# A change to a kernel

A Trainium2 kernel in Tile for eight cores. Each change is traced through the code before it is run; then its result is given, and at the end why.

## The inputs

From the reference program:

~~~python
kernel_name = 'mk_decoder_preln_d1_seqx_r2_537330'
~~~

The reference program's inputs, by name, type and shape, before any split over the cores:

~~~text
x: bfloat16 [4, 1024, 1024]
ctx_1024: bfloat16 [4, 1024, 512]
L0_attn_Wa: bfloat16 [64, 1024]
L0_attn_ba: bfloat16 [64]
L0_attn_Wb: bfloat16 [64, 1024]
L0_attn_bb: bfloat16 [64]
L0_attn_Wout: bfloat16 [1024, 64]
L0_attn_bout: bfloat16 [1024]
L0_xattn_Wq: bfloat16 [128, 512]
L0_xattn_bq: bfloat16 [128]
L0_xattn_Wk: bfloat16 [128, 512]
L0_xattn_bk: bfloat16 [128]
L0_ffn_factors: bfloat16 [8, 1024, 1024]
L0_ffn_bias: bfloat16 [1024]
~~~

## The kernel

This version passes the check below.

~~~python
import concourse.bass as bass
import concourse.tile as tile
from concourse import mybir
from concourse.libnrt import (
    PhysicalAddress,
    get_dma_mask_from_physical,
    logical_to_physical_core_id,
)
ACT = mybir.ActivationFunctionType
ALU = mybir.AluOpType
AX = mybir.AxisListType
ET = mybir.EngineType
BF = mybir.dt.bfloat16
F32 = mybir.dt.float32
EPS = 1e-5
GROUPS = [list(range(8))]
def input_shard_spec():
    return {
        "x": (("core_a", "core_b"), "hbm", None),
        "ctx_1024": (("core_a", "core_b"), "hbm", None),
        "L0_ffn_factors": (None, ("core_a", "core_b", "hbm"), None),
    }
def _route(arm, to_rank):
    lg = arm.logical
    base = lg - lg % 8
    phys = logical_to_physical_core_id(base + to_rank, arm.node_id_4, trn_type="TRN2")
    pa = PhysicalAddress.from_phys(phys, node_id=arm.node_id_4)
    mask = get_dma_mask_from_physical(arm.pa.phys, phys)
    return pa, mask
PROGRAM = (
    "xs0:D wkT wqT wkE:D xp0:P wqE:D cT1 xm_0:P cT0 xn0:P cE1:A xs1:D cE0:A xT0 xs3:D xp1:P k xE0:A "
    "xm_1:P y1:P xn1:D q kE:A xs2:D xp3:P xT1 qE:A ks:P wabT xE1:A xn3:D xm_3:P e20 wabE:D xp2:P xT3 "
    "y3:P e00 xn2:D xE3:A e30 m00:D xT2 xm_2:P m30:D e31 xE2:A e01 y2:P m31:D g0 m01:D g1 mc3:D y0:D "
    "th0:A ex30:A m20:D woT0 sc0:D th1:A woT1 wp11:P ex31:A e21 mc0:D e11 sc1:D ex01:A e10 zz3:P "
    "m21:D ex00:A hs:P m11:D woE0:A pr3:P woE1:A mc2:D zz0:D ex20:A m10:D wp12:P aT3 pr0:D ex21:A "
    "s20:D aT0 wp13:P aE3:A zz2:D x10 mc1:D aE0:D ex11:A wp14:P pr2:D ws0 ex10:A pS0:D as3:P zz1:P "
    "as0:P pr1:D aT2 pP0:P s21:D wE0:A aT1 wp15:P aE2:A pM0:D x11 pN10:D wp16:P pN00:A aE1:D pT10 "
    "as2:P pT00 pS1:D pE10:A x1t wp17:P pE00:A xa000 as1:P pS3:D pP1:P xa001 W:P pM1:D pP3:P pN01:D "
    "pN11:A xa011 pM3:D qA0:D pN03:A pT11 pT01 pE11:A xa010 pE01:A pN13:A pT03 qS0:D xa101 pE03:D "
    "qP0:P xa110 qM0:D qN00:A qN10:D xa111 qT00 qT10 qE00:D xa100 qE10:D ff01 qA1:D qS1:D ff00 qP1:P "
    "ev01:D qM1:D os01:P qN01:D qN11:A qT01 ev00:D qT11 pT13 qE11:A qE01:D x12 os00:P pE13:A ff10 "
    "pS2:D pP2:P ff11 ev10:D pM2:D os10:P pN12:A pN02:A x13 ev11:D os11:P pT02 xa311 pE02:D xa300 "
    "xa301 pT12 qA3:D xa310 pE12:D xa211 qS3:D xa201 qP3:P qM3:D xa200 qN03:D qN13:A qT13 qA2:D qT03 "
    "xa210 qE03:A qE13:D fq300 qS2:D fq310 eq300:D qP2:P oq300:P qM2:D fq301 eq310:D qN02:A oq310:P "
    "qN12:A fq311 eq301:D oq301:P qT02 eq311:D qT12 qE02:A oq311:P qE12:D fq210 fq200 eq210:D "
    "oq210:P fq211 eq200:D oq200:P fq201 eq211:D oq211:P eq201:D oq201:P "
).split()
BANKS = {
    "X00": 5, "X01": 0, "X10": 3, "X11": 2, "X20": 1, "X21": 0, "X30": 5, "X31": 7,
    "Y0": 4, "Y1": 7, "aT0": 3, "aT1": 7, "aT2": 4, "aT3": 7, "cT0": 3, "cT1": 2,
    "e00": 3, "e01": 7, "e10": 6, "e11": 2, "e20": 1, "e21": 4, "e30": 4, "e31": 6,
    "g0": 0, "g1": 2, "k": 5, "pT00": 1, "pT01": 1, "pT02": 4, "pT03": 4, "pT10": 6,
    "pT11": 6, "pT12": 6, "pT13": 6, "q": 6, "qT00": 6, "qT01": 7, "qT02": 4, "qT03": 2,
    "qT10": 1, "qT11": 4, "qT12": 6, "qT13": 3, "wabT": 0, "wkT": 0, "woT0": 5, "woT1": 0,
    "wqT": 1, "ws0": 1, "xT0": 4, "xT1": 7, "xT2": 5, "xT3": 2,
}
def kernel(tc: tile.TileContext, ins: dict, outs: list) -> None:
    nc = tc.nc
    PE, DVE, AC, GP, SP = nc.tensor, nc.vector, nc.scalar, nc.gpsimd, nc.sync
    out = outs[0]
    pid = nc.partition_id()
    half = pid % 2
    ohalf = (pid + 1) % 2
    is0 = pid == 0
    x = ins["x"][0]
    ctx = ins["ctx_1024"][0]
    fac = ins["L0_ffn_factors"]
    with (
        tc.sbuf_pool(name="const", bufs=1) as cp,
        tc.sbuf_pool(name="work", bufs=2) as wp,
        tc.sbuf_pool(name="small", bufs=8) as sp,
        tc.psum_pool(name="ps", bufs=1) as pp,
    ):
        xt = cp.tile([128, 4, 1024], BF, name="xt")
        obuf = xt
        ctxn = cp.tile([128, 4, 512], BF, name="ctxn")
        fact = [cp.tile([128, 2, 1024], BF, name=f"fact{i}") for i in range(4)]
        wab = cp.tile([128, 1024], BF, name="wab")
        wout = cp.tile([128, 8, 64], BF, name="wout")
        wqk = cp.tile([128, 2, 512], BF, name="wqk")
        bab = cp.tile([128, 1], BF, name="bab")
        bqk = cp.tile([128, 2], BF, name="bqk")
        woutT = cp.tile([65, 1024], BF, name="woutT")
        biasb = cp.tile([128, 1024], BF, name="biasb")
        ident = cp.tile([128, 128], BF, name="ident")
        wabT = cp.tile([128, 8, 128], BF, name="wabT")
        wqkT = [cp.tile([128, 4, 128], BF, name=f"wqkT{i}") for i in range(2)]
        ctxT = [cp.tile([128, 4, 256], BF, name=f"ctxT{i}") for i in range(2)]
        qT = cp.tile([128, 512], BF, name="qT")
        kT = [cp.tile([128, 512], BF, name=f"kT{i}") for i in range(2)]
        xnT = [cp.tile([128, 8, 256], BF, name=f"xnT{i}") for i in range(2)]
        yt = cp.tile([128, 4, 1024], BF, name="yt")
        ab = [cp.tile([128, 256], F32, name=f"ab{i}") for i in range(2)]
        hloc = cp.tile([64, 512], F32, name="hloc")
        hfix = cp.tile([64, 1], F32, name="hfix")
        hsend = cp.tile([64, 2], F32, name="hsend")
        h0 = cp.tile([64, 1], F32, name="h0")
        hsA = cp.tile([65, 128], BF, name="hsA")
        hsB = cp.tile([65, 384], BF, name="hsB")
        atO = cp.tile([128, 4, 8, 128], BF, name="atO")
        atP = cp.tile([128, 4, 8, 128], BF, name="atP")
        wsum = cp.tile([128, 1024], BF, name="wsum")
        wfull = cp.tile([128, 8192], BF, name="wfull")
        recv = cp.tile([128, 4, 2, 7, 512], BF, name="recv")
        mhalf = cp.tile([128, 1], F32, name="mhalf")
        mone = cp.tile([128, 1], F32, name="mone")
        warm = cp.tile([128, 1], F32, name="warm")
        zeros = cp.tile([128, 512], BF, name="zeros")
        DVE.memset(warm[:], 0.0)
        AC.activation(warm[:], warm[:], ACT.Exp)
        GP.memset(zeros[:], 0.0)
        SP.dma_start(out=xt[:, 0, :], in_=x[0:128, :])
        SP.dma_start(out=wqk[:, 1, :], in_=ins["L0_xattn_Wk"][:, :])
        SP.dma_start(out=wqk[:, 0, :], in_=ins["L0_xattn_Wq"][:, :])
        SP.dma_start(out=ctxn[:], in_=ctx.rearrange("(t p) c -> p t c", p=128))
        SP.dma_start(out=xt[:, 1, :], in_=x[128:256, :])
        SP.dma_start(out=xt[:, 2, :], in_=x[256:384, :])
        SP.dma_start(out=xt[:, 3, :], in_=x[384:512, :])
        SP.dma_start(out=wab[0:64, :], in_=ins["L0_attn_Wa"][:, :])
        SP.dma_start(out=wab[64:128, :], in_=ins["L0_attn_Wb"][:, :])
        GP.memset(ident[:], 0.0)
        GP.affine_select(out=ident[:], in_=ident[:], compare_op=ALU.not_equal, fill=1.0,
                         base=0, pattern=[[-1, 128]], channel_multiplier=1)
        GP.memset(mhalf[:], -0.5)
        GP.memset(mone[:], -1.0)
        DVE.memset(hsend[:], 0.0)
        DVE.memset(hsA[64:65, :], 1.0)
        DVE.memset(hsB[64:65, :], 1.0)
        with nc.allow_non_contiguous_dma(reason="bias columns"):
            SP.dma_start(out=bqk[:, 1:2], in_=ins["L0_xattn_bk"].rearrange("(p o) -> p o", o=1))
            SP.dma_start(out=bqk[:, 0:1], in_=ins["L0_xattn_bq"].rearrange("(p o) -> p o", o=1))
            SP.dma_start(out=bab[0:64, :], in_=ins["L0_attn_ba"].rearrange("(p o) -> p o", o=1))
            SP.dma_start(out=bab[64:128, :], in_=ins["L0_attn_bb"].rearrange("(p o) -> p o", o=1))
        SP.dma_start(out=wout[:], in_=ins["L0_attn_Wout"].rearrange("(t p) s -> p t s", p=128))
        SP.dma_start(out=woutT[64:65, :], in_=ins["L0_attn_bout"].rearrange("(o d) -> o d", o=1))
        fac_v = fac.rearrange("r p e -> p r e")
        def after(dma, ins_):
            tc.add_manual_dep(dma.ins if hasattr(dma, "ins") else dma, ins_.ins.name if hasattr(ins_, "ins") else ins_.name,
                              mybir.DependencyInfo(mybir.DependencyClass.Sync, mybir.DependencyReason.DATA), reason="late load")
        def late_loads(r, ins_):
            after(SP.dma_start(out=fact[r][:], in_=fac_v[:, 2 * r:2 * r + 2, :]), ins_)
        with tc.collective(
            replica_groups=GROUPS,
            shared_outs=[h0[:], kT[1][:], atP[:], wfull[:], recv[:]],
            sems=17,
        ) as cc, tc.manual_schedule(engines={ET.PE, ET.DVE, ET.Activation, ET.Pool}):
            s_h, s_k, s_w = cc.sems[0], cc.sems[1], cc.sems[2]
            s_at = cc.sems[3:5]
            s_o = cc.sems[5:17]
            def pair_send(sem, pick):
                for arm in tc.SwitchCoreId([ET.Pool], n=512):
                    r = arm.logical % 8
                    pa, mask = _route(arm, r ^ 1)
                    dst, src = pick(r % 2)
                    cc.remote_dma(dst, src, remote_sem=sem, pid=pa.pnc,
                                  routing_id=pa.rid, dma_engine_mask=mask)
            def small(name, n=1):
                return sp.tile([128, n], F32, name=name)
            def bank(key, shape, dt):
                return pp.tile(shape, dt, name=f"B{BANKS[key]}")
            eng_of = {"A": AC, "D": DVE, "P": GP}
            def copy(e, dst, src):
                if e == "A":
                    return AC.copy(out=dst, in_=src)
                return DVE.tensor_copy(dst, src)
            V = {}
            O = {}
            def ln(key):
                return V.setdefault(key, {})
            def bn(d, c, src):
                if c == 0:
                    d["st"] = sp.tile([128, 2, 6], F32, name="st")
                DVE.bn_stats(d["st"][:, c, :], src)
            def bn_end(d, scale=None):
                d["mv"], d["ve"], d["rs"], d["nm"] = small("mv", 2), small("ve"), small("rs"), small("nm")
                DVE.bn_aggr(d["mv"][:], d["st"][:].rearrange("p a b -> p (a b)"))
                if scale is None:
                    DVE.tensor_scalar(d["ve"][:], d["mv"][:, 1:2], EPS, None, op0=ALU.add)
                else:
                    DVE.tensor_scalar(d["ve"][:], d["mv"][:, 1:2], EPS, scale, op0=ALU.add, op1=ALU.mult)
            def rstd(d):
                GP.tensor_tensor(d["rs"][:], d["ve"][:], mhalf[:], op=ALU.pow)
            def transposes(key, src, n):
                p = V["ps", key] = bank(key, [128, n, 128], BF)
                for b in range(n):
                    PE.transpose(p[:, b, :], src[:, b * 128:(b + 1) * 128], ident[:])
            def xs(j, e):
                d = ln(("x", j))
                if e == "A":
                    sx = d["sx"] = small("sx", 2)
                    junk = wp.tile([128, 1024], BF, name="ex")
                    AC.activation(junk[:], xt[:, j, :], ACT.Identity, accum_out=sx[:, 0:1])
                    AC.activation(junk[:], xt[:, j, :], ACT.Square, accum_out=sx[:, 1:2])
                    return
                for c in range(2):
                    bn(d, c, xt[:, j, c * 512:(c + 1) * 512])
                bn_end(d)
            def xp(j, e):
                d = ln(("x", j))
                if "sx" in d:
                    d["mv"], d["ve"], d["rs"], d["nm"], d["ms"] = small("mv", 2), small("ve"), small("rs"), small("nm"), small("ms")
                    GP.tensor_scalar(d["mv"][:, 0:1], d["sx"][:, 0:1], 1.0 / 1024, 0.0, op0=ALU.mult, op1=ALU.add)
                    GP.tensor_scalar(d["ms"][:], d["mv"][:, 0:1], d["mv"][:, 0:1], -EPS, op0=ALU.mult, op1=ALU.add)
                    GP.tensor_scalar(d["ve"][:], d["sx"][:, 1:2], 1.0 / 1024, d["ms"][:], op0=ALU.mult, op1=ALU.subtract)
                rstd(d)
            def xm_(j, e):
                d = ln(("x", j))
                d["r1"] = small("r1")
                GP.tensor_scalar(d["nm"][:], d["mv"][:, 0:1], -1.0, d["rs"][:], op0=ALU.mult, op1=ALU.mult)
                GP.tensor_scalar(d["r1"][:], d["rs"][:], 1.0, 0.0, op0=ALU.add, op1=ALU.add)
            def xn(j, e):
                d = ln(("x", j))
                xn_ = d["xn"] = wp.tile([128, 1024], BF, name="xn")
                if e == "P":
                    GP.tensor_scalar(xn_[:], xt[:, j, :], d["rs"][:], d["nm"][:], op0=ALU.mult, op1=ALU.add)
                else:
                    DVE.tensor_scalar(xn_[:], xt[:, j, :], d["mv"][:, 0:1], d["rs"][:], op0=ALU.subtract, op1=ALU.mult)
            def xT(j, e):
                transposes(f"xT{j}", ln(("x", j))["xn"], 8)
            def xE(j, e):
                copy(e, xnT[j // 2][:, :, (j % 2) * 128:(j % 2 + 1) * 128], V["ps", f"xT{j}"][:])
            def y(j, e):
                d = ln(("x", j))
                eng_of[e].tensor_scalar(yt[:, j, :], xt[:, j, :], d["r1"][:], d["nm"][:], op0=ALU.mult, op1=ALU.add)
            def g(i, e):
                pab = V["ps", f"g{i}"] = bank(f"g{i}", [128, 256], F32)
                for b in range(8):
                    PE.matmul(pab[:], lhsT=wabT[:, b, :], rhs=xnT[i][:, b, :], start=b == 0, stop=b == 7)
            def th(i, e):
                AC.activation(ab[i][:], V["ps", f"g{i}"][:], ACT.Tanh, bias=bab[:])
            def sc(i, e):
                DVE.tensor_tensor_scan(hloc[:, i * 256:(i + 1) * 256], ab[i][0:64, :], ab[i][64:128, :],
                                       0.0 if i == 0 else hloc[:, 255:256], op0=ALU.mult, op1=ALU.add)
                if i == 1:
                    DVE.tensor_copy(hsend[:, 0:1], hloc[:, 511:512])
            def hs_send(e):
                pair_send(s_h, lambda c: (h0[:], hsend[:, c:c + 1]))
                cc.wait_inc(s_h, 16, acquire=[h0[:]])
            def s2(j, e):
                if j == 0:
                    DVE.tensor_tensor_scan(hsA[0:64, :], ab[0][0:64, 0:128], ab[0][64:128, 0:128],
                                           h0[:], op0=ALU.mult, op1=ALU.add)
                    DVE.tensor_copy(hfix[:], hsA[0:64, 127:128])
                else:
                    DVE.tensor_tensor_scan(hsB[0:64, 0:128], ab[0][0:64, 128:256], ab[0][64:128, 128:256],
                                           hfix[:], op0=ALU.mult, op1=ALU.add)
                    DVE.tensor_tensor_scan(hsB[0:64, 128:384], ab[1][0:64, :], ab[1][64:128, :],
                                           hsB[0:64, 127:128], op0=ALU.mult, op1=ALU.add)
            def hsT(j):
                return hsA[:] if j == 0 else hsB[:, (j - 1) * 128:j * 128]
            def wT(i, e):
                key = "wk" if i else "wq"
                transposes(key + "T", wqk[:, i, :], 4)
            def wE_(i, e):
                copy(e, wqkT[i][:], V["ps", ("wk" if i else "wq") + "T"][:])
            def wabT_(e):
                transposes("wabT", wab, 8)
            def wabE(e):
                copy(e, wabT[:], V["ps", "wabT"][:])
            def woT(t, e):
                p = V["ps", f"woT{t}"] = bank(f"woT{t}", [128, 512], BF)
                for b in range(4):
                    PE.transpose(p[0:64, b * 128:(b + 1) * 128], wout[:, t * 4 + b, :], ident[:])
            def woE(t, e):
                copy(e, woutT[0:64, t * 512:(t + 1) * 512], V["ps", f"woT{t}"][0:64, :])
            def ws(c, e):
                p = V["ps", f"ws{c}"] = bank(f"ws{c}", [128, 512], F32)
                for r in range(8):
                    PE.matmul(p[:], lhsT=ident[:], rhs=fact[r // 2][:, r % 2, c * 512:(c + 1) * 512], start=r == 0, stop=r == 7)
            def wE(c, e):
                copy(e, wsum[:, c * 512:(c + 1) * 512], V["ps", f"ws{c}"][:])
            def wp_(c, r, e):
                cs = slice(c * 512, (c + 1) * 512)
                if r == 1:
                    V["wacc", c] = cp.tile([128, 512], F32, name=f"wacc{c}")
                acc = V["wacc", c]
                GP.tensor_tensor(wsum[:, cs] if r == 7 else acc[:], fact[0][:, 0, cs] if r == 1 else acc[:],
                                 fact[r // 2][:, r % 2, cs], op=ALU.add)
            def W(e):
                w_inc = cc.remote_dma_broadcast_einops(wfull[:].rearrange("p (r f) -> p r f", r=8), wsum[:], remote_sem=s_w, repeat="R p f -> S p R f")
                cc.wait_inc(s_w, w_inc, acquire=[wfull[:]])
            def cT(t, e):
                p = V["ps", f"cT{t}"] = bank(f"cT{t}", [128, 4, 2, 128], BF)
                for u in range(2):
                    for b in range(4):
                        PE.transpose(p[:, b, u, :], ctxn[:, t * 2 + u, b * 128:(b + 1) * 128], ident[:])
            def cE(t, e):
                copy(e, ctxT[t][:].rearrange("p b (u n) -> p b u n", u=2), V["ps", f"cT{t}"][:])
            def qk(i, e):
                p = V["ps", i] = bank("qk"[i], [128, 512], F32)
                for t in range(2):
                    for b in range(4):
                        PE.matmul(p[:, t * 256:(t + 1) * 256], lhsT=wqkT[i][:, b, :], rhs=ctxT[t][:, b, :], start=b == 0, stop=b == 3)
            def qkE(i, e):
                V["qk", i] = AC.activation((kT[0] if i else qT)[:], V["ps", i][:], ACT.Identity, bias=bqk[:, i:i + 1])
                if i == 0:
                    for r in range(4):
                        late_loads(r, V["qk", 0])
                    SP.dma_start(out=biasb[:], in_=ins["L0_ffn_bias"].rearrange("(o d) -> o d", o=1).to_broadcast([128, 1024]))
            def ks(e):
                pair_send(s_k, lambda c: (kT[1][:], kT[0][:]))
                cc.wait_inc(s_k, 16, acquire=[kT[1][:]])
            def sm(t):
                return V.setdefault(("sm", t), {})
            def en(t, h, e):
                d = sm(t)
                p = d[h] = bank(f"e{t}{h}", [128, 512], F32)
                PE.matmul(p[:], lhsT=qT[:, t * 128:(t + 1) * 128], rhs=kT[h][:], start=True, stop=True)
            def m(t, h, e):
                d = sm(t)
                if "mx" not in d:
                    d["mx"], d["nmx"], d["z"], d["zz"], d["rz"] = small("mx", 2), small("nmx"), small("z", 2), small("zz"), small("rz")
                DVE.reduce_max(d["mx"][:, h:h + 1], d[h][:], axis=AX.X)
            def mc(t, e):
                d = sm(t)
                DVE.tensor_scalar(d["nmx"][:], d["mx"][:, 0:1], d["mx"][:, 1:2], -1.0, op0=ALU.max, op1=ALU.mult)
            def ex(t, h, e):
                d = sm(t)
                if "ex" not in d:
                    d["ex"] = wp.tile([128, 1024], BF, name="ex")
                AC.activation(d["ex"][:, h * 512:(h + 1) * 512], d[h][:], ACT.Exp, bias=d["nmx"][:], accum_out=d["z"][:, h:h + 1])
            def zz(t, e):
                d = sm(t)
                if e == "P":
                    GP.tensor_scalar(d["zz"][:], d["z"][:, 0:1], 1.0, d["z"][:, 1:2], op0=ALU.mult, op1=ALU.add)
                    GP.tensor_tensor(d["rz"][:], d["zz"][:], mone[:], op=ALU.pow)
                    return
                DVE.tensor_scalar(d["zz"][:], d["z"][:, 0:1], d["z"][:, 1:2], None, op0=ALU.add)
                DVE.reciprocal(d["rz"][:], d["zz"][:])
            def pr(t, e):
                d = sm(t)
                p_ = d["pr"] = wp.tile([128, 1024], BF, name="pr")
                if e == "P":
                    GP.tensor_scalar(p_[:], d["ex"][:], d["rz"][:], 0.0, op0=ALU.mult, op1=ALU.add)
                else:
                    DVE.tensor_scalar(p_[:], d["ex"][:], d["rz"][:], None, op0=ALU.mult)
            def aT(t, e):
                transposes(f"aT{t}", sm(t)["pr"], 8)
            def aE(t, e):
                p = V["ps", f"aT{t}"]
                copy(e, atO[:, t, :, :], p[:])
            def as_(t, e):
                for arm in tc.SwitchCoreId([ET.Pool], n=512):
                    pa, mask = _route(arm, (arm.logical % 8) ^ 1)
                    for h in range(2):
                        cc.remote_dma(atP[:, t, (1 - h) * 4:(2 - h) * 4, :].rearrange("p b m -> p (b m)"),
                                      atO[:, t, h * 4:h * 4 + 4, :].rearrange("p b m -> p (b m)"),
                                      remote_sem=s_at[t // 2], pid=pa.pnc, routing_id=pa.rid, dma_engine_mask=mask)
                sent.append(t)
                if t ^ 1 in sent:
                    cc.wait_inc(s_at[t // 2], 64, acquire=[atP[:, t // 2 * 2:t // 2 * 2 + 2, :, :]])
            XS, PX, xTs, sent = {}, {}, {}, []
            def own_first(c):
                return bass.ds(half * 512, 512) if c == 0 else bass.ds(ohalf * 512, 512)
            def w_piece(b, c, o, n):
                first, second = (half, ohalf) if b < 4 else (ohalf, half)
                at = first * 4608 if c == b // 4 else first * 3584 + 512
                return wfull[:, bass.ds(at + ((b % 4) * 1024 + o), n)]
            def yi(j, c, e):
                if c == 0:
                    XS[j] = [bank(f"X{j}{i}", [128, 512], F32) for i in range(2)]
                d = ln(("x", j))
                if e == "A":
                    AC.activation(XS[j][c][:], xt[:, j, own_first(c)], ACT.Identity, scale=d["r1"][:], bias=d["nm"][:])
                else:
                    DVE.tensor_scalar(XS[j][c][:], xt[:, j, own_first(c)], d["r1"][:], d["nm"][:], op0=ALU.mult, op1=ALU.add)
            def x1t(e):
                PX[3] = [bank(f"Y{c}", [128, 512], F32) for c in range(2)]
                for c in range(2):
                    PE.matmul(PX[3][c][:], lhsT=ident[:], rhs=yt[:, 3, own_first(c)], start=True, stop=False)
                    PE.matmul(PX[3][c][:], lhsT=hsT(3), rhs=woutT[:, own_first(c)], start=False, stop=True)
            def x1(j, e):
                pre = j in XS
                if not pre:
                    XS[j] = [bank(f"X{j}{c}", [128, 512], F32) for c in range(2)]
                PX.setdefault(j, XS[j])
                for c in range(2):
                    if not pre:
                        PE.matmul(XS[j][c][:], lhsT=ident[:], rhs=yt[:, j, own_first(c)], start=True, stop=False)
                    PE.matmul(XS[j][c][:], lhsT=hsT(j), rhs=woutT[:, own_first(c)], start=False, stop=True, skip_group_check=pre)
            def pS(j, e):
                d = ln(("p", j))
                for c in range(2):
                    bn(d, c, PX[j][c][:])
                bn_end(d)
            def qA(j, e):
                bn(ln(("q", j)), 0, XS[j][0][:])
            def qS(j, e):
                d = ln(("q", j))
                bn(d, 1, XS[j][1][:])
                bn_end(d, 8.0)
            def lnM(n, j, e):
                d = ln((n, j))
                DVE.scalar_tensor_tensor(d["nm"][:], d["mv"][:, 0:1], -1.0, d["rs"][:], op0=ALU.mult, op1=ALU.mult)
            def lnN(n, c, j, e):
                d = ln((n, j))
                x_ = d["n", c] = wp.tile([128, 512], BF, name=f"n{c}")
                src = (PX if n == "p" else XS)[j][c]
                if e == "A":
                    AC.activation(x_[:], src[:], ACT.Identity, scale=d["rs"][:], bias=d["nm"][:])
                else:
                    DVE.tensor_scalar(x_[:], src[:], d["rs"][:], d["nm"][:], op0=ALU.mult, op1=ALU.add)
            def lnT(n, c, j, e):
                transposes(f"{n}T{c}{j}", ln((n, j))["n", c], 4)
            def lnE(n, c, j, e):
                x_ = xTs[n, c, j] = wp.tile([128, 4, 128], BF, name=f"{n}T{c}", bufs=4 if n == "p" else 2)
                copy(e, x_[:], V["ps", f"{n}T{c}{j}"][:])
            def xa(j, c, u, e):
                us = slice(u * 256, (u + 1) * 256)
                for b in range(8):
                    PE.matmul(XS[j][c][:, us], lhsT=xTs["p", b // 4, j][:, b % 4, :], rhs=(atO, atP)[c][:, 2 * u:2 * u + 2, b, :],
                              start=False, stop=b == 7, skip_group_check=True)
            def piece(c, q):
                if q is None:
                    return 0, 512
                return q * 256, 256
            def ff(j, c, e, q=None):
                o, n = piece(c, q)
                for b in range(8):
                    PE.matmul(XS[j][c][:, o:o + n], lhsT=xTs["q", b // 4, j][:, b % 4, :], rhs=w_piece(b, c, o, n),
                              start=False, stop=b == 7, skip_group_check=True)
            def ev(j, c, e, q=None):
                o, n = piece(c, q)
                bs = bass.ds((ohalf if c else half) * 512 + o, n)
                DVE.tensor_tensor(obuf[:, j, c * 512 + o:c * 512 + o + n], XS[j][c][:, o:o + n], biasb[:, bs], op=ALU.add)
            o_v = out.rearrange("b t d -> (b t) d").rearrange("(r j p) d -> j p r d", j=4, p=128)
            def os_(j, c, e, q=None):
                o, n = piece(c, q)
                cs = slice(c * 512 + o, c * 512 + o + n)
                other = slice((1 - c) * 512 + o, (1 - c) * 512 + o + n)
                sem = s_o[2 * j + c] if q is None else s_o[4 * j - 4 + 2 * c + q]
                for arm in tc.SwitchCoreId([ET.Pool], n=512):
                    r = arm.logical % 8
                    if r:
                        pa, mask = _route(arm, 0)
                        cc.remote_dma(recv[:, j, c, r - 1, o:o + n], obuf[:, j, cs], remote_sem=sem,
                                      pid=pa.pnc, routing_id=pa.rid, dma_engine_mask=mask)
                    else:
                        cc.wait_inc(sem, 3 * 16 + 4 * 8, acquire=[recv[:, j, c, :, o:o + n]])
                SP.dma_start(out=o_v[j, :, 0, cs], in_=obuf[:, j, cs], cond=is0)
                SP.dma_start(out=o_v[j, :, 1:8:2, other], in_=recv[:, j, c, 0:7:2, o:o + n], cond=is0)
                SP.dma_start(out=o_v[j, :, 2:8:2, cs], in_=recv[:, j, c, 1:7:2, o:o + n], cond=is0)
            two = {"m": m, "ex": ex, "e": en, "yi": yi, "ff": ff, "ev": ev, "os": os_}
            one = {"xs": xs, "xp": xp, "xm_": xm_, "xn": xn, "xT": xT, "xE": xE, "y": y, "g": g, "th": th, "sc": sc,
                   "s2": s2, "cT": cT, "cE": cE, "woT": woT, "woE": woE, "ws": ws, "wE": wE, "mc": mc, "zz": zz,
                   "pr": pr, "aT": aT, "aE": aE, "as": as_, "pS": pS, "qA": qA, "qS": qS}
            zero = {"hs": hs_send, "wabT": wabT_, "wabE": wabE, "W": W, "ks": ks, "x1t": x1t}
            for t in range(4):
                for h in range(2):
                    for k, f in two.items():
                        O[f"{k}{t}{h}"] = lambda e, f=f, t=t, h=h: f(t, h, e)
                for k, f in one.items():
                    O[f"{k}{t}"] = lambda e, f=f, t=t: f(t, e)
                O[f"x1{t}"] = lambda e, t=t: x1(t, e)
                for n in "pq":
                    O[f"{n}P{t}"] = lambda e, n=n, t=t: rstd(ln((n, t)))
                    O[f"{n}M{t}"] = lambda e, n=n, t=t: lnM(n, t, e)
                    for c in range(2):
                        for k, f in (("N", lnN), ("T", lnT), ("E", lnE)):
                            O[f"{n}{k}{c}{t}"] = lambda e, f=f, n=n, c=c, t=t: f(n, c, t, e)
                for c in range(2):
                    for u in range(2):
                        O[f"xa{t}{c}{u}"] = lambda e, t=t, c=c, u=u: xa(t, c, u, e)
            for c in range(2):
                for r in range(1, 8):
                    O[f"wp{c}{r}"] = lambda e, c=c, r=r: wp_(c, r, e)
            O.update(zero)
            for c in range(2):
                for q in range(2):
                    for j in (2, 3):
                        for k, f in (("fq", ff), ("eq", ev), ("oq", os_)):
                            O[f"{k}{j}{c}{q}"] = lambda e, f=f, j=j, c=c, q=q: f(j, c, e, q)
            for i, n in enumerate("qk"):
                O[f"w{n}T"] = lambda e, i=i: wT(i, e)
                O[f"w{n}E"] = lambda e, i=i: wE_(i, e)
                O[n] = lambda e, i=i: qk(i, e)
                O[f"{n}E"] = lambda e, i=i: qkE(i, e)
            wu = pp.tile([128, 512], F32, name="B7")
            for _ in range(4):
                PE.matmul(wu[:], lhsT=zeros[:, 0:128], rhs=zeros[:], start=True, stop=True)
            for item in PROGRAM:
                n, _, e = item.partition(":")
                O[n](e)
~~~

## The check

Each version is built for the chip and then run in the instruction-level simulator with its race detector on. The run must end, and the outputs must be finite and agree with the reference within bounds. A version can fail by a data race, a semaphore race, a deadlock, NaN or inf, wrong values, a read of memory that it has not written, or a refusal by the build. The simulator fills memory that was never written with NaN and refuses most reads of bytes that still belong to an earlier tile. Tile gives a tile its slot at its first write; tiles of one tag take their slots in the order in which the code first writes them, while other ready work may be reordered; a deadlock over slots is found when the kernel is built.

## Change 1, to the kernel above

~~~diff
--- before.py
+++ after.py
@@ -28,31 +28,31 @@
     mask = get_dma_mask_from_physical(arm.pa.phys, phys)
     return pa, mask
 PROGRAM = (
-    "xs0:D wkT wqT wkE:D xp0:P wqE:D cT1 xm_0:P cT0 xn0:P cE1:A xs1:D cE0:A xT0 xs3:D xp1:P k xE0:A "
-    "xm_1:P y1:P xn1:D q kE:A xs2:D xp3:P xT1 qE:A ks:P wabT xE1:A xn3:D xm_3:P e20 wabE:D xp2:P xT3 "
-    "y3:P e00 xn2:D xE3:A e30 m00:D xT2 xm_2:P m30:D e31 xE2:A e01 y2:P m31:D g0 m01:D g1 mc3:D y0:D "
-    "th0:A ex30:A m20:D woT0 sc0:D th1:A woT1 wp11:P ex31:A e21 mc0:D e11 sc1:D ex01:A e10 zz3:P "
-    "m21:D ex00:A hs:P m11:D woE0:A pr3:P woE1:A mc2:D zz0:D ex20:A m10:D wp12:P aT3 pr0:D ex21:A "
-    "s20:D aT0 wp13:P aE3:A zz2:D x10 mc1:D aE0:D ex11:A wp14:P pr2:D ws0 ex10:A pS0:D as3:P zz1:P "
-    "as0:P pr1:D aT2 pP0:P s21:D wE0:A aT1 wp15:P aE2:A pM0:D x11 pN10:D wp16:P pN00:A aE1:D pT10 "
-    "as2:P pT00 pS1:D pE10:A x1t wp17:P pE00:A xa000 as1:P pS3:D pP1:P xa001 W:P pM1:D pP3:P pN01:D "
-    "pN11:A xa011 pM3:D qA0:D pN03:A pT11 pT01 pE11:A xa010 pE01:A pN13:A pT03 qS0:D xa101 pE03:D "
-    "qP0:P xa110 qM0:D qN00:A qN10:D xa111 qT00 qT10 qE00:D xa100 qE10:D ff01 qA1:D qS1:D ff00 qP1:P "
-    "ev01:D qM1:D os01:P qN01:D qN11:A qT01 ev00:D qT11 pT13 qE11:A qE01:D x12 os00:P pE13:A ff10 "
-    "pS2:D pP2:P ff11 ev10:D pM2:D os10:P pN12:A pN02:A x13 ev11:D os11:P pT02 xa311 pE02:D xa300 "
-    "xa301 pT12 qA3:D xa310 pE12:D xa211 qS3:D xa201 qP3:P qM3:D xa200 qN03:D qN13:A qT13 qA2:D qT03 "
-    "xa210 qE03:A qE13:D fq300 qS2:D fq310 eq300:D qP2:P oq300:P qM2:D fq301 eq310:D qN02:A oq310:P "
-    "qN12:A fq311 eq301:D oq301:P qT02 eq311:D qT12 qE02:A oq311:P qE12:D fq210 fq200 eq210:D "
-    "oq210:P fq211 eq200:D oq200:P fq201 eq211:D oq211:P eq201:D oq201:P "
+    "xs0:D wkT wqT wkE:A wqE:A xp0:P cT1 xm_0:P cT0 xn0:P cE1:A xs1:D cE0:A xT0 xs3:D xp1:P xs2:A q "
+    "xm_1:P wabT y1:D xp3:P xn1:D k qE:A xn3:D xp2:P xE0:D xT1 kE:A wabE:D xT3 xE1:A ks:P e30 xn2:D "
+    "e10 xm_2:P m30:D xE3:A xT2 y2:P m10:D e00 xE2:A g0 m00:D xm_3:P y0:D e01 th0:A y3:D g1 m01:D "
+    "sc0:D woT0 th1:A woT1 mc0:D e11 sc1:D woE1:A e31 ex01:A e21 m11:D hs:P ex00:A e20 m31:D wp11:P "
+    "woE0:A zz0:D mc3:D mc1:D pr0:P m21:D ex30:A m20:D ex31:A wp12:P aT0 s20:D ex11:A s21:D x10 "
+    "aE0:A wp13:P ws0 ex10:A mc2:D pS0:D zz3:P ex21:A wp14:P ex20:A zz1:D x11 zz2:D wE0:A pP0:P "
+    "pr1:D as0:P pM0:D pr2:D aT1 pN00:A wp15:P pr3:D aT2 aE1:D pN10:A pT00 aE2:D aT3 as1:P pE00:A "
+    "pS1:D pT10 as2:P x13 pE10:A wp16:P aE3:A xa000 pS3:D as3:P xa001 pP1:P wp17:P pM1:D xa010 "
+    "pN01:D pN11:A qA0:D W:P pT11 pT01 pP3:P pE11:D xa011 pE01:A pM3:D pN03:A pN13:D xa101 qS0:D "
+    "pT03 xa100 pE03:D qP0:P pT13 qA1:D xa110 pE13:D qM0:D xa111 qN00:A qN10:D qT10 qT00 qE10:D "
+    "xa300 qE00:D qS1:D ff01 qP1:P qM1:D qN11:D ff00 ev01:D qN01:D os01:P qT11 ev00:D qT01 xa301 "
+    "qE01:A os00:P qE11:A x12 qA3:D ff11 pS2:D pP2:P xa310 ev11:D pM2:D os11:P xa311 pN02:A pN12:D "
+    "pT12 qS3:D pT02 ff10 pE02:A pE12:A qP3:P qM3:D qN13:A xa200 ev10:D qN03:A os10:P qT13 qT03 "
+    "qE13:A xa210 qE03:D fq300 xa201 eq300:D oq300:P xa211 qA2:D fq310 qS2:D fq301 eq310:D qP2:P "
+    "oq310:P qM2:D fq311 eq301:D qN02:A qN12:D oq301:P qT02 eq311:D qT12 qE02:A oq311:P qE12:D fq200 "
+    "fq210 eq200:D oq200:P fq201 eq210:D oq210:P fq211 eq201:D oq201:P eq211:D oq211:P "
 ).split()
 BANKS = {
-    "X00": 5, "X01": 0, "X10": 3, "X11": 2, "X20": 1, "X21": 0, "X30": 5, "X31": 7,
-    "Y0": 4, "Y1": 7, "aT0": 3, "aT1": 7, "aT2": 4, "aT3": 7, "cT0": 3, "cT1": 2,
-    "e00": 3, "e01": 7, "e10": 6, "e11": 2, "e20": 1, "e21": 4, "e30": 4, "e31": 6,
-    "g0": 0, "g1": 2, "k": 5, "pT00": 1, "pT01": 1, "pT02": 4, "pT03": 4, "pT10": 6,
-    "pT11": 6, "pT12": 6, "pT13": 6, "q": 6, "qT00": 6, "qT01": 7, "qT02": 4, "qT03": 2,
-    "qT10": 1, "qT11": 4, "qT12": 6, "qT13": 3, "wabT": 0, "wkT": 0, "woT0": 5, "woT1": 0,
-    "wqT": 1, "ws0": 1, "xT0": 4, "xT1": 7, "xT2": 5, "xT3": 2,
+    "X00": 1, "X01": 2, "X10": 7, "X11": 4, "X20": 2, "X21": 1, "X30": 5, "X31": 6,
+    "aT0": 4, "aT1": 3, "aT2": 5, "aT3": 0, "cT0": 3, "cT1": 2, "e00": 4, "e01": 6,
+    "e10": 3, "e11": 7, "e20": 6, "e21": 5, "e30": 2, "e31": 0, "g0": 7, "g1": 0,
+    "k": 7, "pT00": 6, "pT01": 0, "pT02": 3, "pT03": 3, "pT10": 3, "pT11": 3, "pT12": 0,
+    "pT13": 0, "q": 5, "qT00": 0, "qT01": 0, "qT02": 0, "qT03": 3, "qT10": 3, "qT11": 3,
+    "qT12": 7, "qT13": 4, "wabT": 6, "wkT": 0, "woT0": 1, "woT1": 5, "wqT": 1, "ws0": 0,
+    "xT0": 4, "xT1": 0, "xT2": 5, "xT3": 1,
 }
 def kernel(tc: tile.TileContext, ins: dict, outs: list) -> None:
     nc = tc.nc
@@ -188,7 +188,7 @@
                 d = ln(("x", j))
                 if e == "A":
                     sx = d["sx"] = small("sx", 2)
-                    junk = wp.tile([128, 1024], BF, name="ex")
+                    junk = wp.tile([128, 1024], BF, name="ex", bufs=3)
                     AC.activation(junk[:], xt[:, j, :], ACT.Identity, accum_out=sx[:, 0:1])
                     AC.activation(junk[:], xt[:, j, :], ACT.Square, accum_out=sx[:, 1:2])
                     return
@@ -317,7 +317,7 @@
             def ex(t, h, e):
                 d = sm(t)
                 if "ex" not in d:
-                    d["ex"] = wp.tile([128, 1024], BF, name="ex")
+                    d["ex"] = wp.tile([128, 1024], BF, name="ex", bufs=3)
                 AC.activation(d["ex"][:, h * 512:(h + 1) * 512], d[h][:], ACT.Exp, bias=d["nmx"][:], accum_out=d["z"][:, h:h + 1])
             def zz(t, e):
                 d = sm(t)
~~~

### Trace

1. The hunks.
 - Hunk 1 replaces PROGRAM, the issue order on PE, DVE, ACT and Pool, and some engine letters. `xs2` goes to `:A`. `y1`, `y0` and `y3` run on D. `x1t` disappears and `x13` moves before the `xa` items.
 - It also replaces BANKS, the map of PSUM tiles to tags B0 to B7 (one buffer each). Keys `Y0`/`Y1` are gone.
 - Hunk 2: the `junk` tile, tag "ex", gets `bufs=3`.
 - Hunk 3: the softmax `ex` tile, the same tag, gets `bufs=3`.

2. Names. Every PROGRAM item must exist in `O`, and every bank key used must be in BANKS. `x1t` was the only user of `bank(f"Y{c}")`. With it absent, `x13` takes `PX.setdefault(j, XS[j])`, so `pS3` and `pN03`/`pN13` read X30/X31. `ws0` is the only `ws` item, and wp11 to wp17 are all present. The twelve output items are os01, os00, os11, os10 and the eight `oq`. Their semaphore indices are 1, 0, 3, 2, then 8 to 11 for j=3 and 4 to 7 for j=2. Each of the 12 is used once.

3. Does removing `x1t` break `x13`? `x13` starts X30/X31 with `start=True`, then adds `hsT(3)`, which is hsB columns 256 to 384, after `s21`. `pS3` follows, then `pN03`, `pN13`, and only then xa300. So the statistics and the normalised reads precede the attention addition in emission order, and Tile orders those WAR pairs. The `xa` matmuls use `start=False`, so they accumulate where bits are set. On `has_written`, the Trainium skill states that a first matmul clears its whole bank and that later ones add where the bit is set; each X tile owns its bank, so no other group clears it.

4. Bank order: does any new tile in a bank get its first write before a reader of the earlier tile in program order? That could be a cycle.
 - B0: wkT, wkE; xT1, xE1; g1, th1; e31, m31, ex31; ws0, wE0; aT3, aE3; pT01, pE01; pT13, pE13; qT00, qE00; qT01, qE01; pT12, pE12; qT02, qE02. For the tight one, `ex31:A wp12:P aT0 s20:D ex11:A s21:D x10 aE0:A wp13:P ws0` shows ex31 first.
 - B1: wqT, wqE; xT3, xE3; woT0, woE0; X00 at x10, ending at ev00; X21 at x12. `ev00:D qT01 xa301 qE01:A os00:P qE11:A x12` holds.
 - B2: cT1, cE1; e30, m30, ex30; X01 at x10, ending at ev01; X20 at x12. ex30 precedes x10.
 - B3: cT0, cE0; e10, m10, ex10; aT1, aE1; pT10, pE10; pT11, pE11; pT03, pE03; qT10, qE10; qT11, qE11; pT02, pE02; qT03.
 - B4: xT0, xE0; e00, m00, ex00; aT0, aE0; X11 at x11, ending at ev11; qT13.
 - B5: q, qE; xT2, xE2; woT1, woE1; e21, m21, ex21; aT2, aE2; X30.
 - B6: wabT, wabE; e01, m01, ex01; e20, m20, ex20; pT00, pE00; X31. `pE00:A pS1:D pT10 as2:P x13` holds.
 - B7: wu; k, kE; g0, th0; e11, m11, ex11; X10 at x11, ending at ev10; qT12.
 No bank inverts. Since the per-engine queues are all cut from one list, no cycle arises from the banks.

5. Tag "ex" with three buffers. First writes: junk (slot 0), ex0 via ex01 (slot 1), ex3 via ex30 (slot 2), ex1 via ex11 (slot 0, junk finished on ACT), ex2 via ex21. The last needs ex0 free. Its reader is `pr0:P`, which stands before `ex21:A`, and for its data `pr0` waits only for zz0. Both calls give the same `bufs=3`, so the tag is consistent.

6. The other rotating tags.
 - "xn" (2): xn0, xn1, xn3, xn2. xn3 follows xT0 and xn2 follows xT1.
 - "pr" (2): pr2 follows aT0. For pr3, `pr2:D aT1 pN00:A wp15:P pr3:D` puts aT1 first.
 - "n0" (2): 00, 01, 03, q00, q01, p02, q03, q02. Each third one follows the transpose of the one two back, for example qN01 after pT03 and pN02 after qT00. "n1" runs alike: qN11 after pT13, qN12 after pT12.
 - "qT0"/"qT1" (2): qE13 and qE03 come after ff00 and ff01; qE02 and qE12 after ff11 and ff10.
 - The eight-deep small tags: the ninth `rs` is written by qP1; x0's is last read by xm_0 and xn0. The ninth `nm` is at qM1; x0's is last read by `y0:D`. Both are long past.

7. The new path `xs2:A`. ACT writes `sx` columns 0 and 1 by `accum_out` in fp32. Identity and Square are simple functions; are they present beside Exp? The Trainium skill says cheap functions sit in every table set as filler, and that the back end places any needed load. `xp2` then forms mv0 = s/1024, ms = mv0² − EPS, ve = q/1024 − ms = variance + EPS. The sign is right, and `rstd` raises it to −0.5. Only mv column 0 is written. Is column 1 read? `xn2:D` and `xm_2` read `d["mv"][:, 0:1]` only. All operands are SBUF, so they are legal for Pool.

8. Producers before consumers.
 - y1 after xm_1, y2 after xm_2, y3 after xm_3, y0 after xm_0, all before x10, x11, x13 and x12.
 - g0 after wabE, xE0, xE1; g1 after xE2 and xE3.
 - The late factor loads are emitted in `qE`, before wp11 and ws0.
 - mc0 after m00, m01; mc3 after m30, m31; mc1 after m10, m11; mc2 after m21, m20. Each `zz` follows both of its `ex` halves: zz0 after ex01 and ex00, zz1 after ex11 and ex10, zz3 after ex30 and ex31, zz2 after ex21 and ex20.
 - s20 follows hs, which follows sc1. x10 follows s21.
 - W follows wE0 and wp17; ff01 follows W.

9. The attention exchange. `as_` raises `s_at[t // 2]` by 2 × 16 = 32 per tile. The order is now as0, as1 (the wait for 64 comes at as1), then as2, as3 (wait at as3). Can one wait be met by other sends? Each pair has its own semaphore and 64 is its full total, so no. Reads: xa000 (atO tiles 0, 1) after aE0, aE1; xa001 (tiles 2, 3) after aE3; xa010 (atP 0, 1) after as1; xa011 (atP 2, 3) after as3. Likewise e01 follows `ks`. All cores run the same list, so the partner's send sits before its own wait.

10. Tail statistics. qA0 follows xa000 and xa001; qS0 follows xa010 and xa011; qA1 follows xa101 and xa100; qS1 follows xa111; qA3 follows xa301; qS3 follows xa311; qA2 and qS2 follow xa211. The `qN` reads precede the `ff`/`fq` writes, and every `ev`/`eq` follows its matching piece. `obuf` aliases `xt`, whose last readers are the early `y` items and, for block 1, `xn1:D`.

11. Space. The growth is one [128, 1024] bf16 buffer, 2 KiB, plus the small tags `sx` and `ms`. Constants come to about 165,100 bytes, work to 30,720 and the small tags to about 4,000, near 200,000 against roughly 212,992. There is more than 5 KiB of room.

12. Weighing. No inversion was found in any bank or tag, no count differs, and no read precedes its writer. The riskiest new access is the reuse of bank 6 for X31 at `x13`, closed by `pE00:A` standing before it; next is the unwritten `mv` column, closed by the `0:1` slices. The forecast is a pass, with a small remainder for a builder check that the printed lines do not show.

Verdict before the run: it passes the check (chance of passing: 91 in 100).

### Result

The version passed the check.

## Why change 1 passed

A near version deadlocked:

~~~text
concourse.bass_interp.DeadlockException: Deadlock detected!
Tile ex_1534 (needed by I-1535, InstActivation from kernel.py::321) is waiting for a slot of tag 'ex' (without tag= or offset=, a tile's tag is its name) of pool 'work' (bufs=2); all of that tag's slots are held by ex_1484, ex_1500.
If the tiles on a line above must be live at the same time, raise bufs= for their tag or give some of them another tag.
Core 0, ins I-1537, InstActivation from kernel.py::321 deadlocked waiting for instruction I-1535, InstActivation from kernel.py::321 to start in instruction I-1537
[cut]
~~~

From that version to this one:

~~~diff
--- before.py
+++ after.py
@@ -189,5 +189,5 @@
                 if e == "A":
                     sx = d["sx"] = small("sx", 2)
-                    junk = wp.tile([128, 1024], BF, name="ex")
+                    junk = wp.tile([128, 1024], BF, name="ex", bufs=3)
                     AC.activation(junk[:], xt[:, j, :], ACT.Identity, accum_out=sx[:, 0:1])
                     AC.activation(junk[:], xt[:, j, :], ACT.Square, accum_out=sx[:, 1:2])
@@ -318,5 +318,5 @@
                 d = sm(t)
                 if "ex" not in d:
-                    d["ex"] = wp.tile([128, 1024], BF, name="ex")
+                    d["ex"] = wp.tile([128, 1024], BF, name="ex", bufs=3)
                 AC.activation(d["ex"][:, h * 512:(h + 1) * 512], d[h][:], ACT.Exp, bias=d["nmx"][:], accum_out=d["z"][:, h:h + 1])
             def zz(t, e):
~~~

The place most likely to break is `ex21:A`, first writer of the fifth "ex" tile. The tag's first writes run: junk (`xs2:A`), ex0 (`ex01`), ex3 (`ex30`), ex1 (`ex11`), ex2 (`ex21`).

With two slots, ex3 and ex1 hold both when ex2 wants one. Their last readers, `pr3:D` and `pr1:D`, stand in DVE order behind `zz2:D`. `zz2` reads the `z` that `ex20:A` and `ex21:A` accumulate. So `ex21` waits for a slot, `zz2` for `ex21`, and both releasing reads for `zz2`.

The near version's message fits. `ex_1534` waits for tag 'ex' (bufs=2) while `ex_1484, ex_1500` hold it; these are likely ex2, ex3 and ex1, since the message gives only numbers. The two `bufs=3` edits are the sole difference.

With three slots, ex2 needs only ex0's slot. `pr0:P` frees that from Pool, after `zz0:D` and ahead of `ex21:A`, independent of `zz2`.

The rule, from the message and from Tile's slot behaviour: a tile's first write starts only when one of its tag's slots is free, whether never used or released by the earlier tile's last access.

The earlier kernel lived with two slots because `pr3:P` stood before `ex20:A`, and `pr0:D` before `ex11:A`.

On a chip. No chip run of this version is shown, and a pass in the simulator leaves that open.

The trace in hindsight. Step 5 decided it: it listed the five tiles in order and found `pr0:P` ahead of `ex21:A`. It did not ask what two slots would do, so the `zz2` cycle that makes the third buffer necessary goes unstated.

Step 9 is loose in "the partner's send sits before its own wait". By default `cc.wait_inc` executes nothing and holds no engine; this core's later reads and writes of the acquired buffers, such as the reads of `atP` in xa010 and xa011, wait for the 64.

Step 12 names bank 6 as "the riskiest new access"; the tight place was the "ex" tag.

Step 11's constants are about 1 KiB low: the printed `const` tiles, with `wacc1`, come to about 166,200 bytes, not 165,100, which still leaves ample room. Recounted: 30,720 work bytes, 64 per `s_at` semaphore and 12 output semaphores hold. The pass settles the remainder left for an unseen builder check.

To carry over. When a reordered program changes the first-write order of a rotating tag, list for each tile the last accesses that release its slot and check that, when all slots are held, at least one slot's releasing accesses are not queued, on their own engine, behind work needing the tile that waits.
